# A change to a kernel

A Trainium2 kernel in raw Bass. Each change is traced through the code before it is run; then its result is given, and at the end why.

## The inputs

The reference program's inputs, by name, type and shape:

~~~text
L0_attn_x: float32 [16, 512, 128]
L0_attn_Wq: float32 [128, 128]
L0_attn_Wk: float32 [32, 128]
L0_attn_Wv: float32 [32, 128]
L0_attn_Wo: float32 [128, 128]
L0_attn_q_gain: float32 [16]
L0_attn_pair_mix: float32 [8, 2, 2]
L0_ffn_router_w: float32 [8, 128]
L0_ffn_w_gate: float32 [8, 256, 128]
L0_ffn_w_up: float32 [8, 256, 128]
L0_ffn_w_down: float32 [8, 128, 256]
~~~

## The kernel

This version passes the check below. Parts that the changes do not touch are left out, as marked.

~~~python
from contextlib import ExitStack
import concourse.bass as bass
import numpy as np
from concourse import mybir
F32 = mybir.dt.float32
F32R = mybir.dt.float32r
BF16 = mybir.dt.bfloat16
I32 = mybir.dt.int32
U32 = mybir.dt.uint32
ALU = mybir.AluOpType
ACT = mybir.ActivationFunctionType
AX = mybir.AxisListType
P = 128
SEQS, SEQ = 16, 512
DIM, HEADS, KV, HD = 128, 16, 4, 8
J = HEADS // KV
WIN = 32
CH = P // WIN
TPS = SEQ // P
NT = SEQS * TPS
TOK = SEQS * SEQ
QF, KF = HEADS * HD, KV * HD
RF = QF + KF
PF = 2 * RF + KF
EXP, FF = 8, 256
CAP = TOK + P
SLACK = EXP * (P - 1) // P
NB = 2 * NT + SLACK + 1
JITTER = 2.0 * 0.01
RT_OPS = 17
SPARE = 8
ROWS = EXP * CAP + SPARE * P
CELLS = SEQS * EXP
U = 8
RMS_EPS, LN_EPS = 1e-6, 1e-5
# ... lines 36 to 42 stand in the diff
class At:
    def __init__(self, i, c):
        self.i, self.c = i, c
    def live(self, n):
        return not isinstance(self.i, int) or 0 <= U * self.i + self.c < n
    @property
    def n(self):
        return self.i * U + self.c
    def mod(self, m):
        return self.c % m
    def per(self, m):
        return self.i * (U // m) + self.c // m
def wait(eng, sem, value):
    if not isinstance(value, int) or value > 0:
        eng.wait_ge(sem, value)
def apart(eng, passed):
    eng.sem_inc(passed, 1)
def run(eng, chain, per, q, at=0):
    count = [at]
    def link(ins):
        count[0] += 1
        ins.then_inc(chain, 1)
        eng.wait_ge(chain, q * per + count[0])
    return link
def steps(eng, total, pro, end, body):
    for s in range(pro):
        body(lambda lag, s=s: At(s // U, s % U - lag))
    with eng.Fori(pro // U, end // U) as i:
        for u in range(U):
            body(lambda lag, u=u: At(i, u - lag))
    for s in range(end, total):
        body(lambda lag, s=s: At(s // U, s % U - lag))
def kernel_body(nc, x, w_proj, rope, gain, wo_self, wo_pair, mix_self, mix_pair, w_router,
# ... lines 76 to 79 left out
    v_dram = nc.dram_tensor("v_rows", (TOK, KF), F32, kind="Internal").ap()
    x_v = x.rearrange("(t p) d -> p t d", p=P)
    out_v = out.rearrange("(t p) d -> p t d", p=P)
    with ExitStack() as ctx:
        def sb(name, shape, dt=F32):
            return ctx.enter_context(nc.sbuf_tensor(name, shape, dt))
        def sem(name):
            return ctx.enter_context(nc.semaphore(name))
        wp = sb("wp", [P, PF])
# ... lines 89 to 92 left out
        wor, wo = sb("wor", [P, DIM]), sb("wo", [P, DIM])
        wr = sb("wr", [P, EXP])
# ... lines 95 to 108 stand in the diff
        ln1, rs1, nb1 = sb("ln1", [P, 2, TPS]), sb("rs1", [P, 2, TPS]), sb("nb1", [P, 2, TPS])
        st2, mv2 = sb("st2", [P, TPS, 6]), sb("mv2", [P, 2, TPS, 2])
        ln2, rs2, nb2 = sb("ln2", [P, 2, TPS]), sb("rs2", [P, 2, TPS]), sb("nb2", [P, 2, TPS])
        xh, xhT = sb("xh", [P, 4, DIM]), sb("xhT", [P, 4, P])
        sq, ss = sb("sq", [P, 4, RF]), sb("ss", [P, 4, RF // HD])
        lnr, rr = sb("lnr", [P, 4, RF // HD]), sb("rr", [P, 4, RF // HD])
# ... lines 115 to 122 stand in the diff
        y, yT = sb("y", [P, 2, QF]), sb("yT", [P, 2, P])
        xn2, xn2T = sb("xn2", [P, 8, DIM]), sb("xn2T", [P, TPS, P])
        lg, dd = sb("lg", [P, TPS, EXP]), sb("dd", [P, 2, TPS, EXP])
        ab, ff = sb("ab", [P, TPS, EXP]), sb("ff", [P, 2, TPS, EXP])
        m12, ee = sb("m12", [P, 2, TPS]), sb("ee", [P, 2, TPS, EXP])
        iw, mi = sb("iw", [P, TPS, EXP]), sb("mi", [P, TPS])
        oh, ms = sb("oh", [P, 2, 2, TPS, EXP]), sb("ms", [P, TPS, EXP])
        keep, sums = sb("keep", [P, 2, TPS, EXP]), sb("sums", [P, 2, TPS])
        both = sb("both", [P, 2, TPS, EXP], BF16)
# ... lines 132 to 141 left out
        past = sb("past", [P, SEQS, 2 * TPS, 2 * EXP])
# ... lines 143 to 149 stand in the diff
        ga = sb("ga", [P, 8, 2, DIM])
        acc, oo = sb("acc", [P, 2, DIM]), sb("oo", [P, 4, DIM])
        chb = ctx.enter_context(nc.psum_tensor("chb", [P, CH, 512], F32))
        pp, pv, tp, pm = (ctx.enter_context(nc.psum_tensor(n, [P, 512], F32))
                          for n in ("pp", "pv", "tp", "pm"))
        tp16 = tp[0:2 * CH * KV, P:P + P // 2].bitcast(BF16)
        LG, PREF, TOT = P, P + TPS * EXP, P + 2 * TPS * EXP
        c_attn, c_moe, c_mem, c_tab, c_zero = (sem(n) for n in (
            "const_attn", "const_moe", "const_mem", "const_tab", "const_zero"))
        passed = sem("passed")
        x_in, v_saved, v_in = sem("x_in"), sem("v_saved"), sem("v_in")
        chain, rt_chain, rk_chain, tb_chain = (sem(n) for n in ("dve_chain", "rt_chain", "rk_chain", "tb_chain"))
        rec_ok, mh_ok, acc_ok = sem("rec_ok"), sem("mh_ok"), sem("acc_ok")
        ln1_stats, act_ln, rstd1, nb1_ok = sem("ln1_stats"), sem("act_ln"), sem("rstd1"), sem("nb1_ok")
        ln2_stats, rstd2, nb2_ok = sem("ln2_stats"), sem("rstd2"), sem("nb2_ok")
        xh_ok, tx_done, xhT_ok, proj_done = sem("xh_ok"), sem("tx_done"), sem("xhT_ok"), sem("proj_done")
        sq_ok, v_ok, t12_ok, ss_ok, rms_ok = (sem(n) for n in ("sq_ok", "v_ok", "t12_ok", "ss_ok", "rms_ok"))
        t3_ok, t4_ok, tr_ok, kprev_ok = sem("t3_ok"), sem("t4_ok"), sem("tr_ok"), sem("kprev_ok")
        kbd_ok, kbdr_ok, qr_ok, smax_done = sem("kbd_ok"), sem("kbdr_ok"), sem("qr_ok"), sem("smax_done")
        max_ok, mm_ok, tm_done, stm_ok = sem("max_ok"), sem("mm_ok"), sem("tm_done"), sem("stm_ok")
        st_done, exp_ok, pv_done, nd_ok, y_ok = (sem(n) for n in ("st_done", "exp_ok", "pv_done", "nd_ok", "y_ok"))
        ty_done, yT_ok, wo_done, x2_ok = sem("ty_done"), sem("yT_ok"), sem("wo_done"), sem("x2_ok")
        xn2_ok, tx2_done, xn2T_ok, lg_done = sem("xn2_ok"), sem("tx2_done"), sem("xn2T_ok"), sem("lg_done")
        lg_read, dd_ok, ee_ok, both_ok = sem("lg_read"), sem("dd_ok"), sem("ee_ok"), sem("both_ok")
        rank_done, rank_read, slot_ok = sem("rank_done"), sem("rank_read"), sem("slot_ok")
        scat = [sem(f"scattered{n}") for n in range(2)]
        cols_ok, colsT_done, tabs_ok, tail_ok, tail_in = (sem(n) for n in (
            "cols_ok", "colsT_done", "tabs_ok", "tail_ok", "tail_in"))
# ... lines 178 to 180 left out
        ht_done, hT_ok, dn_done, yb_ok = sem("ht_done"), sem("hT_ok"), sem("dn_done"), sem("yb_ok")
# ... lines 182 to 188 stand in the diff
        def _(sp):
# ... lines 190 to 226 left out
            sp.wait_ge(tail_in, EXP * 16)
            sp.wait_ge(c_zero, SPARE * 16)
            for n in range(2):
# ... lines 230 to 236 stand in the diff
                sp.dma_start(xb[:, b.mod(4), :], xs_dram[bass.ds(at, P), :])\
# ... lines 238 to 242 left out
            def slot(at, only=None):
                b = at(B_LOAD)
                if b.live(NB):
                    load(b)
                b = at(B_STORE)
                if b.live(NB):
                    store(b)
# ... lines 250 to 254 left out
            def turn(i, first=None, second=None):
                for u in range(U):
                    slot(lambda lag, u=u: At(i, u - lag))
                    if u == 2 and second is not None:
                        store_out(second * TPS + 2, 1)
                    if u == 6 and first is not None:
                        store_out(first * TPS, 0)
# ... lines 262 to 277 left out
        def _(act):
# ... lines 279 to 289 left out
            def step(at):
# ... lines 291 to 296 left out
                if t.live(NT):
                    r = t.mod(4)
                    act.wait_ge(ss_ok, t.n + 1)
                    nc.scalar.activation(lnr[:, r, :], ss[:, r, :], ACT.Ln, bias=HD * RMS_EPS).then_inc(act_ln, 1)
# ... lines 301 to 307 stand in the diff
                    if r > 0:
                        nc.scalar.copy(qk[0:WIN, r, RF:RF + KF], qk[P - WIN:P, r - 1, QF:RF])
                    for c in range(CH - 1):
# ... lines 311 to 320 stand in the diff
                    act.wait_ge(proj_done, t.n + 1)
                    wait(act, ss_ok, t.n - 3)
                    nc.scalar.activation(sq[:, t.mod(4), :], pp[:, 0:RF], ACT.Square).then_inc(sq_ok, 1)
# ... lines 324 to 327 left out
                if t.live(NT):
                    v, par = t.mod(4), t.mod(8) // 4
                    act.wait_ge(nb1_ok, t.per(4) + 1)
# ... lines 331 to 345 stand in the diff
                    if t.live(NT) and t.mod(4) == u:
                        par, q = t.mod(8) // 4, t.per(4)
                        act.wait_ge(stats, 2 * (q + 1))
                        nc.scalar.activation(ln[:, par, :], mv[:, par, :, 1], ACT.Ln, bias=LN_EPS).then_inc(done, 1)
                        act.wait_ge(done, 2 * q + 1)
                        nc.scalar.activation(rs[:, par, :], ln[:, par, :], ACT.Exp, scale=-0.5).then_inc(done, 1)
# ... lines 352 to 371 stand in the diff
                    act.wait_ge(nb2_ok, t.per(4) + 1)
                    wait(act, scat[par], t.per(8) * 2 * TPS * 16)
                    for v in range(TPS):
# ... lines 375 to 380 stand in the diff
                    wait(act, lg_done, t.per(4))
                    nc.scalar.copy(xn2T[:, :, :], tp[:, :].rearrange("p (v n) -> p v n", v=TPS)).then_inc(xn2T_ok, 1)
            act.wait_ge(c_mem, 1)
            steps(act, NT + L_SCAT + 1, PRO, NT, step)
            def slot(at):
                b = at(B_BT)
                if b.live(NB):
                    act.wait_ge(bt_done, b.n + 1)
                    wait(act, gu_done, b.n - 3)
                    nc.scalar.copy(xbT[:, b.mod(4), :], bt_ps[b.mod(2)][:, 0:P]).then_inc(xbT_ok, 1)
                b = at(B_HT)
                if b.live(NB):
                    act.wait_ge(ht_done, b.n + 1)
                    wait(act, dn_done, b.n - 3)
                    nc.scalar.copy(hT[:, b.mod(4), :], chb[:, 2 + b.mod(2), 0:FF]).then_inc(hT_ok, 1)
                b = at(B_GU)
                if b.live(NB):
                    act.wait_ge(gu_done, b.n + 1)
                    wait(act, h_ok, b.n - 1)
                    nc.scalar.activation(sil[:, b.mod(2), :], chb[:, b.mod(2), 0:FF], ACT.Silu).then_inc(sil_ok, 1)
# ... lines 401 to 403 left out
        def _(pe):
# ... lines 405 to 436 stand in the diff
                    m = both[:, t.mod(8) // 4, :, :]
# ... lines 438 to 444 left out
                    for v in range(TPS):
# ... lines 446 to 513 stand in the diff
                        for half in range(2):
                            for c in range(CH):
# ... lines 516 to 524 left out
                                last = nc.tensor.matmul(pv[c * WIN:(c + 1) * WIN, what * P:(what + 1) * P], lhs,
                                                        pT[:, t.mod(2), c, half * P:(half + 1) * P],
                                                        start=(half == 0), stop=(half == 1 or first),
                                                        tile_position=(0, c * WIN))
                    last.then_inc(pv_done, 1)
                t = at(L_TX2)
                if t.live(NT) and t.mod(4) == 3:
                    par = t.mod(8) // 4
                    pe.wait_ge(xn2_ok, t.per(4) + 1)
# ... lines 534 to 542 stand in the diff
                    pe.wait_ge(xn2T_ok, t.per(4) + 1)
                    if b.live(NT):
                        pe.wait_ge(x2_ok, b.n + 1)
                    for v in range(TPS):
# ... lines 547 to 552 stand in the diff
                last = nc.tensor.transpose(pm[0:1, n * P:(n + 1) * P], cols[:, n:n + 1], ident[:, :])
# ... lines 554 to 562 stand in the diff
                    pe.wait_ge(xbT_ok, b.n + 1)
                    wait(pe, h_ok, b.n - 1)
                    nc.tensor.matmul(chb[:, b.mod(2), :], xbT[:, b.mod(4), :], wgu[:, e, :],
                                     start=True, stop=True).then_inc(gu_done, 1)
                b = at(B_HT)
                if b.live(NB):
                    pe.wait_ge(h_ok, b.n + 1)
                    wait(pe, hT_ok, b.n - 1)
                    for k in range(2):
                        last = nc.tensor.transpose(chb[:, 2 + b.mod(2), k * P:(k + 1) * P],
                                                   h[:, b.mod(4), k * P:(k + 1) * P], ident[:, :])
                    last.then_inc(ht_done, 1)
                b = at(B_BT)
                if b.live(NB):
                    pe.wait_ge(xb_in[b.mod(4)], (b.per(4) + 1) * 16)
                    wait(pe, xbT_ok, b.n - 1)
                    nc.tensor.transpose(bt_ps[b.mod(2)][:, 0:P], xb[:, b.mod(4), :], ident[:, :]).then_inc(bt_done, 1)
                b = at(B_DN)
                if b.live(NB):
                    e = expert(b)
                    pe.wait_ge(hT_ok, b.n + 1)
                    wait(pe, yb_ok, b.n - 1)
                    for k in range(2):
# ... lines 586 to 592 stand in the diff
            nc.vector.memset(zero[:, :], 0.0).then_inc(chain, 1)
# ... lines 594 to 604 left out
            def stats(st, mv, t0, par, done, q):
                for v in range(TPS):
                    last = nc.vector.bn_stats(st[:, v, :], xa[:, t0 + v, :])
                last.then_inc(done, 1)
                dve.wait_ge(done, 2 * q + 1)
                apart(dve, passed)
                for v in range(TPS):
                    last = nc.vector.bn_aggr(mv[:, par, v, :], st[:, v, :])
                last.then_inc(done, 1)
# ... lines 614 to 620 stand in the diff
# ... lines 621 to 624 left out
                link(nc.vector.tensor_tensor(oh[:, par, k, :, :], iw[:, :, :], over_experts(mi[:, :]), ALU.is_equal))
# ... lines 626 to 634 stand in the diff
                link(nc.vector.tensor_reduce(m12[:, 0, :], lg[:, :, :], AX.X, ALU.max))
# ... lines 636 to 640 left out
                wait(dve, ee_ok, q)
                nc.vector.tensor_tensor(dd[:, 1, :, :], ms[:, :, :], over_experts(m12[:, 1, :]), ALU.subtract)\
# ... lines 643 to 648 stand in the diff
                                                    in1=dd[:, :, :, :], op0=ALU.mult, op1=ALU.add))
            def weigh(t):
                q, par = t.per(4), t.mod(8) // 4
                link = run(dve, rt_chain, RT_OPS, q, RT_OPS - 3)
                dve.wait_ge(ee_ok, q + 1)
                link(nc.vector.scalar_tensor_tensor(out=keep[:, :, :, :], in0=ff[:, :, :, :], scalar=0.0,
# ... lines 655 to 663 stand in the diff
                dve.wait_ge(rank_done, q + 1)
# ... lines 665 to 673 left out
# ... lines 674 to 679 stand in the diff
# ... lines 680 to 685 left out
                    nc.vector.tensor_tensor(y[:, t.mod(2), :].rearrange("p (h d) -> p h d", d=HD),
                                            nd[:, 0:P].rearrange("p (h d) -> p h d", d=HD),
                                            rec[:, :].unsqueeze(2).to_broadcast([P, HEADS, HD]), ALU.mult)\
                      .then_inc(y_ok, 1)
# ... lines 690 to 733 stand in the diff
# ... lines 734 to 746 left out
                for lag, u, mv, rs, nb, ready, done in ((1, 0, mv1, rs1, nb1, rstd1, nb1_ok),
                                                        (L_NB2, 3, mv2, rs2, nb2, rstd2, nb2_ok)):
                    t = at(lag)
                    if t.live(NT) and t.mod(4) == u:
                        par = t.mod(8) // 4
# ... lines 752 to 768 stand in the diff
# ... lines 769 to 803 left out
            link(nc.vector.scalar_tensor_tensor(out=low[0][:, EXP:CELLS], in0=nblk[:, 0:CELLS - EXP], scalar=0.0,
# ... lines 805 to 811 stand in the diff
            nc.vector.scalar_tensor_tensor(out=shifts_v[:, :, 0], in0=least[:, :], scalar=float(P), in1=first_slot,
# ... lines 813 to 820 left out
            def slot(at):
                b = at(B_GU)
                if b.live(NB):
                    dve.wait_ge(sil_ok, b.n + 1)
                    wait(dve, ht_done, b.n - 3)
                    nc.vector.tensor_tensor(h[:, b.mod(4), :], sil[:, b.mod(2), :], chb[:, b.mod(2), FF:2 * FF],
                                            ALU.mult).then_inc(h_ok, 1)
                b = at(B_DN)
                if b.live(NB):
                    dve.wait_ge(dn_done, b.n + 1)
                    wait(dve, yb_out[b.mod(4)], b.per(4) * 16)
                    nc.vector.tensor_copy(yb[:, b.mod(4), :], dn_ps[b.mod(2)][:, 0:DIM]).then_inc(yb_ok, 1)
# ... lines 833 to 842 left out
            def turn(i, m=None, half=0):
                for u in range(U):
                    slot(lambda lag, u=u: At(i, u - lag))
                    if m is not None and u % 2:
                        combine(m, half * TPS + u // 2)
# ... lines 848 to 865 left out
        def _(pool):
            def step(at):
# ... lines 868 to 879 stand in the diff
                    pool.wait_ge(t12_ok, t.n + 1)
                    nc.gpsimd.tensor_tensor(t3[:, r, :], t1[:, r, :], t2[:, r, :], ALU.add).then_inc(t3_ok, 1)
# ... lines 882 to 932 left out
    wq, wk, wv, wo = (a["L0_attn_" + n] for n in ("Wq", "Wk", "Wv", "Wo"))
# ... lines 934 to 946 left out
def _constants():
# ... lines 948 to 953 left out
    rope = np.stack([np.concatenate([np.tile(m, (1, HEADS)), np.tile(m, (1, KV)) * HD ** 0.5], 1)
# ... lines 955 to 960 stand in the diff
    smq[:WIN] = np.tile(np.eye(WIN), (1, J))
    smk[:WIN] = np.concatenate([np.tile(cur, (1, KV)), np.tile(old, (1, KV))], 1)
    stsel = np.zeros((P, CH, KV, WIN))
# ... lines 964 to 968 left out
    stmask[:WIN] = np.stack([np.tile(cur.T, (1, J)), np.tile(old.T, (1, J))], 1)
    cell_e = np.tile(np.arange(EXP), SEQS)
# ... lines 971 to 981 stand in the diff
        "stmask_in": stmask.astype(bfloat16),
# ... lines 983 to 1001 left out
~~~

## The check

Each version is built for the chip and then run in the instruction-level simulator with its race detector on. The run must end, and the outputs must be finite and agree with the reference within bounds. A version can fail by a data race, a semaphore race, a deadlock, NaN or inf, wrong values, a read of memory that it has not written, or a refusal by the build. The simulator fills memory that was never written with NaN and refuses most reads of bytes that still belong to an earlier tile.

## Change 1, to the kernel above

~~~diff
--- before.py
+++ after.py
@@ -36,7 +36,7 @@
 NEG = -1.7e38
 assert NB % U == 0 and KF == WIN and QF == P
 (L_XHAT, L_PROJ, L_RMS, L_TR, L_KBD, L_SMAX, L_ST, L_PV, L_OUT) = (2, 3, 4, 5, 6, 7, 8, 9, 10)
-(L_LN2, L_NB2, L_XN2, L_TX2, L_RT, L_RANK, L_SCAT) = (10, 11, 12, 13, 14, 15, 19)
+(L_WO, L_NB2, L_XN2, L_TX2, L_RT, L_RANK, L_SCAT) = (11, 12, 13, 14, 15, 16, 20)
 PRO = 24
 (B_LOAD, B_BT, B_GU, B_HT, B_DN, B_STORE) = (0, 2, 3, 4, 5, 6)
 C_FIRST = 4
@@ -95,14 +95,14 @@
         wgu = sb("wgu", [P, EXP, 2 * FF])
         wdn = sb("wdn", [P, EXP, 2, DIM])
         ident, ident16 = sb("ident", [P, P]), sb("ident16", [P, P], BF16)
-        kvmask = sb("kvmask", [P, KV, WIN])
+        kvmask = sb("kvmask", [P, 2, KV, WIN])
         oneblk = sb("oneblk", [P, KF])
         smq, smk = sb("smq", [P, P], BF16), sb("smk", [P, 2 * P], BF16)
         stsel = sb("stsel", [P, CH, P], BF16)
         stmov = sb("stmov", [P, 2, 2, P], BF16)
         tri = sb("tri", [P, 2, P], BF16)
         region = sb("region", [P, EXP])
-        cells = sb("cells", [P, 2 * CELLS + 2 + EXP])
+        cells = sb("cells", [P, 2 * CELLS + 2 + EXP + NB])
         zero = sb("zero", [P, DIM])
         xa = sb("xa", [P, NT, DIM])
         st1, mv1 = sb("st1", [P, TPS, 6]), sb("mv1", [P, 2, TPS, 2])
@@ -115,8 +115,8 @@
         t1, t2, t3, t4 = (sb(f"t{n}", [P, 4, RF]) for n in range(1, 5))
         vtok, vext = sb("vtok", [P, 8, KF]), sb("vext", [P, 8, CH, KF])
         qk = sb("qk", [P, 4, QF + 2 * KF])
-        kbd = sb("kbd", [P, 4, 2, KV, WIN])
-        kbdr, qr = sb("kbdr", [P, 4, 2, KV, WIN], F32R), sb("qr", [P, 4, QF], F32R)
+        kbd = sb("kbd", [P, 4, 2, 2, KV, WIN])
+        kbdr, qr = sb("kbdr", [P, 4, 2, 2, KV, WIN], F32R), sb("qr", [P, 4, QF], F32R)
         mx, mm = sb("mx", [P, 2, CH * KV]), sb("mm", [P, 2, 2, CH * KV], BF16)
         pT = sb("pT", [P, 2, CH, 2 * P])
         nd, rec = sb("nd", [P, 2 * P]), sb("rec", [P, HEADS])
@@ -143,7 +143,9 @@
         row_all = sb("row_all", [P, NT, 2], U32)
         off, delta = sb("off", [P, CELLS + 1]), sb("delta", [P, CELLS])
         ind, cols = sb("ind", [P, 4, CELLS]), sb("cols", [P, 4])
-        tabs, tail = sb("tabs", [1, 4, P], I32), sb("tail", [1, EXP], I32)
+        tabs, tail = sb("tabs", [1, 2 * P], I32), sb("tail", [1, EXP], I32)
+        digits, packed = sb("digits", [1, NB // U, U]), sb("packed", [1, NB // U], I32)
+        summed = sb("summed", [1, NB // U])
         xb, xbT = sb("xb", [P, 4, DIM]), sb("xbT", [P, 4, P])
         sil, h, hT = sb("sil", [P, 2, FF]), sb("h", [P, 4, FF]), sb("hT", [P, 4, FF])
         yb = sb("yb", [P, 4, DIM])
@@ -182,7 +184,6 @@
         limits_ok, row_chain, comb_ok = sem("limits_ok"), sem("row_chain"), sem("comb_ok")
         gath = [sem(f"gathered{n}") for n in range(2 * TPS)]
         stored = [sem(f"stored{n}") for n in range(2)]
-        tabs_flat = tabs[:, :, :].rearrange("a b c -> a (b c)")
         bt_ps, dn_ps = (tp, pm), (pp, pv)
         block = ctx.enter_context(nc.Block())
         @block.sync
@@ -230,7 +231,7 @@
                 sp.wait_ge(scat[n], NT * 16)
             sp.wait_ge(tabs_ok, 1)
             def addr(b):
-                return sp.value_load(tabs_flat[0:1, bass.ds(b, 1)], min_val=0, max_val=ROWS - P)
+                return sp.value_load(tabs[0:1, bass.ds(b, 1)], min_val=0, max_val=ROWS - P)
             def load(b):
                 at = addr(b.n)
                 wait(sp, bt_done, b.n - 3)
@@ -301,7 +302,7 @@
                     act.wait_ge(act_ln, t.n + 1)
                     wait(act, t4_ok, t.n - 3)
                     nc.scalar.activation(rr[:, r, :], lnr[:, r, :], ACT.Exp, scale=-0.5).then_inc(rms_ok, 1)
-                t = at(L_TR)
+                t = at(L_KBD)
                 if t.live(NT):
                     r = t.mod(4)
                     act.wait_ge(tr_ok, t.n + 1)
@@ -311,10 +312,8 @@
                         last = nc.scalar.copy(qk[(c + 1) * WIN:(c + 2) * WIN, r, RF:RF + KF],
                                               qk[c * WIN:(c + 1) * WIN, r, QF:RF])
                     last.then_inc(kprev_ok, 1)
-                t = at(L_KBD)
-                if t.live(NT):
-                    act.wait_ge(tr_ok, t.n + 1)
-                    wait(act, smax_done, t.n - 3)
+                if t.live(NT):
+                    wait(act, smax_done, 2 * t.n - 6)
                     nc.scalar.copy(qr[:, t.mod(4), :], qk[:, t.mod(4), 0:QF]).then_inc(qr_ok, 1)
                 t = at(L_PROJ)
                 if t.live(NT):
@@ -331,15 +330,10 @@
                     wait(act, tx_done, t.n - 3)
                     nc.scalar.activation(xh[:, v, :], xa[:, t.n, :], ACT.Identity, scale=rs1[:, par, v:v + 1],
                                          bias=nb1[:, par, v:v + 1]).then_inc(xh_ok, 1)
-                t = at(L_OUT)
-                if t.live(NT):
-                    act.wait_ge(ty_done, t.n + 1)
-                    wait(act, wo_done, t.n - 1)
-                    nc.scalar.copy(yT[:, t.mod(2), :], tp[:, 2 * P:3 * P]).then_inc(yT_ok, 1)
-                t = at(L_RT)
-                if t.live(NT) and t.mod(4) == 3:
-                    act.wait_ge(dd_ok, t.per(4) + 1)
-                    nc.scalar.activation(ee[:, :, :, :], dd[:, :, :, :], ACT.Exp).then_inc(ee_ok, 1)
+                t = at(L_KBD)
+                if t.live(NT):
+                    act.wait_ge(kbd_ok, t.n + 1)
+                    nc.scalar.copy(kbdr[:, t.mod(4), :, :, :, :], kbd[:, t.mod(4), :, :, :, :]).then_inc(kbdr_ok, 1)
                 for lag, u, stats, mv, ln, rs, done in ((1, 0, ln1_stats, mv1, ln1, rs1, rstd1),
                                                         (L_NB2, 3, ln2_stats, mv2, ln2, rs2, rstd2)):
                     t = at(lag)
@@ -352,20 +346,27 @@
                 t = at(L_ST)
                 if t.live(NT):
                     r = t.mod(2)
-                    act.wait_ge(st_done, t.n + 1)
                     wait(act, pv_done, t.n - 1)
-                    if t.mod(4) == 0:
-                        nc.scalar.activation(pT[:, r, 0, 0:P], chb[:, 0, 0:P], ACT.Exp)
-                        nc.scalar.activation(pT[:, r, 1, :], chb[:, 1, 0:2 * P], ACT.Exp)
-                    else:
-                        nc.scalar.activation(pT[:, r, 0:2, :], chb[:, 0:2, 0:2 * P], ACT.Exp)
-                    nc.scalar.activation(pT[:, r, 2:4, :], chb[:, 2:4, 0:2 * P], ACT.Exp).then_inc(exp_ok, 1)
+                    for half in range(2):
+                        act.wait_ge(st_done, 2 * t.n + half + 1)
+                        if t.mod(4) == 0 and half == 0:
+                            nc.scalar.activation(pT[:, r, 0, 0:P], chb[:, 0, 0:P], ACT.Exp)
+                            last = nc.scalar.activation(pT[:, r, 1, :], chb[:, 1, 0:2 * P], ACT.Exp)
+                        else:
+                            two = slice(2 * half, 2 * half + 2)
+                            last = nc.scalar.activation(pT[:, r, two, :], chb[:, two, 0:2 * P], ACT.Exp)
+                        last.then_inc(exp_ok, 1)
                 t = at(L_SMAX)
                 if t.live(NT):
                     act.wait_ge(tm_done, t.n + 1)
-                    wait(act, st_done, t.n - 1)
+                    wait(act, st_done, 2 * t.n - 2)
                     nc.scalar.copy(stmov[0:2 * CH * KV, t.mod(2), :, :],
                                    tp16.unsqueeze(1).to_broadcast([2 * CH * KV, 2, P])).then_inc(stm_ok, 1)
+                t = at(L_OUT)
+                if t.live(NT):
+                    act.wait_ge(ty_done, t.n + 1)
+                    wait(act, wo_done, t.n - 1)
+                    nc.scalar.copy(yT[:, t.mod(2), :], tp[:, 2 * P:3 * P]).then_inc(yT_ok, 1)
                 t = at(L_XN2)
                 if t.live(NT) and t.mod(4) == 3:
                     par = t.mod(8) // 4
@@ -375,6 +376,10 @@
                         last = nc.scalar.activation(xn2[:, TPS * par + v, :], xa[:, t.n - 3 + v, :], ACT.Identity,
                                                     scale=rs2[:, par, v:v + 1], bias=nb2[:, par, v:v + 1])
                     last.then_inc(xn2_ok, 1)
+                t = at(L_RT)
+                if t.live(NT) and t.mod(4) == 3:
+                    act.wait_ge(dd_ok, t.per(4) + 1)
+                    nc.scalar.activation(ee[:, :, :, :], dd[:, :, :, :], ACT.Exp).then_inc(ee_ok, 1)
                 t = at(L_TX2)
                 if t.live(NT) and t.mod(4) == 3:
                     act.wait_ge(tx2_done, t.per(4) + 1)
@@ -405,32 +410,75 @@
             pe.wait_ge(c_attn, 20 * 16)
             pe.wait_ge(c_mem, 3)
             def step(at):
+                t = at(L_SMAX)
+                if t.live(NT):
+                    r = t.mod(4)
+                    pe.wait_ge(kbdr_ok, t.n + 1)
+                    pe.wait_ge(qr_ok, t.n + 1)
+                    for pair in range(2):
+                        wait(pe, exp_ok, 2 * t.n - 1 + pair)
+                        rows = slice(pair * 2 * WIN, (pair + 1) * 2 * WIN)
+                        both_chunks = [(c, P if r == 0 and c == 0 else 2 * P) for c in (2 * pair, 2 * pair + 1)]
+                        for c, w in both_chunks:
+                            nc.tensor.matmul(chb[:, c, 0:w], smq[:, :], smk[:, 0:w], start=True, stop=False)
+                        for c, w in both_chunks:
+                            k = kbdr[rows, r, c % 2, :, :, :].rearrange("p a b c -> p (a b c)")
+                            last = nc.tensor.matmul(chb[:, c, 0:w], qr[rows, r, :], k[:, 0:w],
+                                                    start=False, stop=True)
+                        last.then_inc(smax_done, 1)
                 t = at(L_PROJ)
                 if t.live(NT):
                     pe.wait_ge(xh_ok, t.n + 1)
+                    b = at(L_OUT + 1)
+                    if b.live(NT):
+                        pe.wait_ge(yT_ok, b.n + 1)
                     b = at(L_SMAX + 1)
                     if b.live(NT):
                         pe.wait_ge(stm_ok, b.n + 1)
                     nc.tensor.transpose(tp[:, 0:P], xh[:, t.mod(4), :], ident[:, :]).then_inc(tx_done, 1)
-                t = at(L_SMAX)
+                t = at(L_WO)
+                if t.live(NT):
+                    pe.wait_ge(yT_ok, t.n + 1)
+                    b = at(L_RANK + 1)
+                    if b.live(NT) and b.mod(4) == 3:
+                        pe.wait_ge(rank_read, b.per(4) + 1)
+                    b = at(L_RT)
+                    if b.live(NT) and b.mod(4) == 3:
+                        pe.wait_ge(lg_read, b.per(4) + 1)
+                    nc.tensor.matmul(pm[:, 0:DIM], yT[:, t.mod(2), :], wo[:, :], start=True, stop=True)\
+                      .then_inc(wo_done, 1)
+                t = at(L_PROJ)
+                if t.live(NT):
+                    pe.wait_ge(xhT_ok, t.n + 1)
+                    wait(pe, t12_ok, t.n)
+                    nc.tensor.matmul(pp[:, 0:PF], xhT[:, t.mod(4), :], wp[:, :], start=True, stop=True)\
+                      .then_inc(proj_done, 1)
+                t = at(L_ST)
                 if t.live(NT):
                     r = t.mod(4)
-                    pe.wait_ge(kbdr_ok, t.n + 1)
-                    pe.wait_ge(qr_ok, t.n + 1)
-                    wait(pe, exp_ok, t.n - 1)
-                    width = [P if r == 0 and c == 0 else 2 * P for c in range(CH)]
-                    for c in range(CH):
-                        nc.tensor.matmul(chb[:, c, 0:width[c]], smq[:, :], smk[:, 0:width[c]], start=True, stop=False)
-                    for c in range(CH):
-                        rows = slice(c * WIN, (c + 1) * WIN)
-                        k = kbdr[rows, r, :, :, :].rearrange("p a b c -> p (a b c)")
-                        last = nc.tensor.matmul(chb[:, c, 0:width[c]], qr[rows, r, :], k[:, 0:width[c]],
-                                                start=False, stop=True)
-                    last.then_inc(smax_done, 1)
+                    pe.wait_ge(stm_ok, t.n + 1)
+                    mov = stmov[:, t.mod(2), :, :].rearrange("p a b -> p (a b)")
+                    k = kbd[:, r, :, :, :, :].rearrange("p n a b c -> p n a (b c)")
+                    for pair in range(2):
+                        b = at(L_SMAX)
+                        if b.live(NT):
+                            pe.wait_ge(max_ok, 2 * b.n + pair + 1)
+                        else:
+                            wait(pe, exp_ok, 2 * t.n - 1 + pair)
+                        rows = slice(pair * 2 * WIN, (pair + 1) * 2 * WIN)
+                        both_chunks = [(c, 1 if r == 0 and c == 0 else 2) for c in (2 * pair, 2 * pair + 1)]
+                        for c, halves in both_chunks:
+                            nc.tensor.matmul(chb[:, c, 0:halves * P], stsel[:, c, :], mov[:, 0:halves * P],
+                                             start=True, stop=False)
+                        for c, halves in both_chunks:
+                            for half in range(halves):
+                                last = nc.tensor.matmul(chb[:, c, half * P:(half + 1) * P], k[rows, c % 2, half, :],
+                                                        qk[rows, r, 0:QF], start=False, stop=(half == halves - 1))
+                        last.then_inc(st_done, 1)
                 t = at(L_RANK)
                 if t.live(NT) and t.mod(4) == 3:
                     pe.wait_ge(both_ok, t.per(4) + 1)
-                    b = at(L_OUT + 1)
+                    b = at(L_WO)
                     if b.live(NT):
                         pe.wait_ge(x2_ok, b.n + 1)
                     pref = pm[:, PREF:PREF + TPS * EXP].rearrange("p (v e) -> p v e", v=TPS)
@@ -446,68 +494,22 @@
                         last = nc.tensor.matmul(pm[:, TOT:TOT + EXP], tri[:, 1, :], m[:, v, :], start=False,
                                                 stop=(v == TPS - 1), skip_group_check=True)
                     last.then_inc(rank_done, 1)
-                t = at(L_PROJ)
-                if t.live(NT):
-                    pe.wait_ge(xhT_ok, t.n + 1)
-                    wait(pe, t12_ok, t.n)
-                    nc.tensor.matmul(pp[:, 0:PF], xhT[:, t.mod(4), :], wp[:, :], start=True, stop=True)\
-                      .then_inc(proj_done, 1)
-                t = at(L_OUT)
-                if t.live(NT):
-                    pe.wait_ge(y_ok, t.n + 1)
+                t = at(L_SMAX)
+                if t.live(NT):
+                    pe.wait_ge(mm_ok, t.n + 1)
                     b = at(L_PROJ)
                     if b.live(NT):
                         pe.wait_ge(xhT_ok, b.n + 1)
                     else:
-                        b = at(L_SMAX + 1)
+                        b = at(L_OUT + 1)
                         if b.live(NT):
-                            pe.wait_ge(stm_ok, b.n + 1)
-                    nc.tensor.transpose(tp[:, 2 * P:3 * P], y[:, t.mod(2), :], ident[:, :]).then_inc(ty_done, 1)
-                t = at(L_ST)
-                if t.live(NT):
-                    r = t.mod(4)
-                    pe.wait_ge(stm_ok, t.n + 1)
-                    pe.wait_ge(kbd_ok, t.n + 1)
-                    b = at(L_SMAX)
-                    if b.live(NT):
-                        pe.wait_ge(max_ok, b.n + 1)
-                    mov = stmov[:, t.mod(2), :, :].rearrange("p a b -> p (a b)")
-                    k = kbd[:, r, :, :, :].rearrange("p a b c -> p a (b c)")
-                    for c in range(CH):
-                        w = P if r == 0 and c == 0 else 2 * P
-                        nc.tensor.matmul(chb[:, c, 0:w], stsel[:, c, :], mov[:, 0:w], start=True, stop=False)
-                    for half in range(2):
-                        for c in range(CH):
-                            if half == 1 and c == 0 and r == 0:
-                                continue
-                            rows = slice(c * WIN, (c + 1) * WIN)
-                            last = nc.tensor.matmul(chb[:, c, half * P:(half + 1) * P], k[rows, half, :],
-                                                    qk[rows, r, 0:QF], start=False,
-                                                    stop=(half == 1 or (c == 0 and r == 0)))
-                    last.then_inc(st_done, 1)
-                t = at(L_OUT)
-                if t.live(NT):
-                    pe.wait_ge(yT_ok, t.n + 1)
-                    b = at(L_RANK)
-                    if b.live(NT) and b.mod(4) == 3:
-                        pe.wait_ge(rank_read, b.per(4) + 1)
-                    b = at(L_RT)
-                    if b.live(NT) and b.mod(4) == 3:
-                        pe.wait_ge(lg_read, b.per(4) + 1)
-                    nc.tensor.matmul(pm[:, 0:DIM], yT[:, t.mod(2), :], wo[:, :], start=True, stop=True)\
-                      .then_inc(wo_done, 1)
-                t = at(L_SMAX)
-                if t.live(NT):
-                    pe.wait_ge(mm_ok, t.n + 1)
-                    b = at(L_OUT)
-                    if b.live(NT):
-                        pe.wait_ge(yT_ok, b.n + 1)
+                            pe.wait_ge(yT_ok, b.n + 1)
                     nc.tensor.transpose(tp16, mm[:, t.mod(2), :, :].rearrange("p a b -> p (a b)"), ident16[:, :])\
                       .then_inc(tm_done, 1)
                 t = at(L_PV)
                 if t.live(NT):
                     r = t.mod(8)
-                    pe.wait_ge(exp_ok, t.n + 1)
+                    pe.wait_ge(exp_ok, 2 * t.n + 2)
                     pe.wait_ge(v_in, (t.per(4) + 1) * KV * 16)
                     wait(pe, nd_ok, t.n)
                     for what in range(2):
@@ -534,9 +536,10 @@
                     b = at(L_SMAX)
                     if b.live(NT):
                         pe.wait_ge(stm_ok, b.n + 1)
-                    b = at(L_OUT)
+                    b = at(L_OUT + 1)
                     if b.live(NT):
                         pe.wait_ge(yT_ok, b.n + 1)
+                    b = at(L_WO)
                     for v in range(TPS):
                         last = nc.tensor.transpose(tp[:, v * P:(v + 1) * P], xn2[:, TPS * par + v, :], ident[:, :])
                     last.then_inc(tx2_done, 1)
@@ -547,6 +550,19 @@
                         last = nc.tensor.matmul(pm[:, LG + v * EXP:LG + (v + 1) * EXP], xn2T[:, v, :], wr[:, :],
                                                 start=True, stop=True)
                     last.then_inc(lg_done, 1)
+                t = at(L_OUT)
+                if t.live(NT):
+                    pe.wait_ge(y_ok, t.n + 1)
+                    b = at(L_SMAX)
+                    if b.live(NT):
+                        pe.wait_ge(stm_ok, b.n + 1)
+                    b = at(L_TX2)
+                    if b.live(NT) and b.mod(4) == 3:
+                        pe.wait_ge(xn2T_ok, b.per(4) + 1)
+                    b = at(L_OUT + 1)
+                    if b.live(NT):
+                        pe.wait_ge(yT_ok, b.n + 1)
+                    nc.tensor.transpose(tp[:, 2 * P:3 * P], y[:, t.mod(2), :], ident[:, :]).then_inc(ty_done, 1)
             steps(pe, NT + L_SCAT + 1, PRO, NT, step)
             pe.wait_ge(cols_ok, 1)
             for n in range(4):
@@ -554,9 +570,11 @@
             last.then_inc(colsT_done, 1)
             pe.wait_ge(tabs_ok, 1)
             pe.wait_ge(c_moe, 32)
-            def expert(b):
-                return pe.value_load(tabs_flat[0:1, bass.ds(b.n + 2 * P, 1)], min_val=0, max_val=EXP - 1)
-            def slot(at):
+            def experts(i):
+                return pe.value_load(packed[0:1, bass.ds(i, 1)], min_val=0, max_val=EXP ** U - 1)
+            def slot(at, words):
+                def expert(b):
+                    return words[b.c // U] // EXP ** b.mod(U) % EXP
                 b = at(B_GU)
                 if b.live(NB):
                     e = expert(b)
@@ -586,7 +604,13 @@
                         last = nc.tensor.matmul(dn_ps[b.mod(2)][:, 0:DIM], hT[:, b.mod(4), k * P:(k + 1) * P],
                                                 wdn[:, e, k, :], start=(k == 0), stop=(k == 1))
                     last.then_inc(dn_done, 1)
-            steps(pe, NB + B_STORE, U, NB, slot)
+            def turn(i, words, upto=U):
+                for u in range(upto):
+                    slot(lambda lag, u=u: At(i, u - lag), words)
+            turn(0, {0: experts(0)})
+            with pe.Fori(1, NB // U) as i:
+                turn(i, {-1: experts(i - 1), 0: experts(i)})
+            turn(NB // U, {-1: experts(NB // U - 1)}, B_STORE)
         @block.vector
         def _(dve):
             nc.vector.memset(qk[:, :, :], 0.0).then_inc(chain, 1)
@@ -614,7 +638,8 @@
             first_slot = cells[:, 0:CELLS]
             step_expert = cells[:, CELLS:2 * CELLS]
             block_no = cells[:, 2 * CELLS:2 * CELLS + 2]
-            order = cells[:, 2 * CELLS + 2:]
+            powers = cells[0:1, 2 * CELLS + 2 + EXP:]
+            order = cells[:, 2 * CELLS + 2:2 * CELLS + 2 + EXP]
             def over_experts(a):
                 return a.unsqueeze(2).to_broadcast([P, TPS, EXP])
             def one_hot(link, k, par):
@@ -626,9 +651,6 @@
             def choose(t):
                 q, par = t.per(4), t.mod(8) // 4
                 link = run(dve, rt_chain, RT_OPS, q)
-                dve.wait_ge(lg_done, q + 1)
-                nc.vector.tensor_copy(lg[:, :, :].rearrange("p v e -> p (v e)"), pm[:, LG:LG + TPS * EXP])\
-                  .then_inc(lg_read, 1)
                 dve.wait_ge(lg_read, q + 1)
                 link(nc.vector.scalar_tensor_tensor(out=ab[:, :, :], in0=lg[:, :, :], scalar=-1.0,
                                                     in1=lg[:, :, :], op0=ALU.mult, op1=ALU.max))
@@ -643,6 +665,9 @@
                   .then_inc(dd_ok, 1)
                 dve.wait_ge(dd_ok, q + 1)
                 one_hot(link, 1, par)
+                wait(dve, rank_done, q - 1)
+                nc.vector.tensor_tensor(both[:, par, :, :], oh[:, par, 0, :, :], oh[:, par, 1, :, :], ALU.add)\
+                  .then_inc(both_ok, 1)
                 for k in range(2):
                     link(nc.vector.tensor_tensor(ff[:, k, :, :], ab[:, :, :], over_experts(m12[:, k, :]), ALU.max))
                 link(nc.vector.scalar_tensor_tensor(out=ff[:, :, :, :], in0=ff[:, :, :, :], scalar=JITTER,
@@ -655,9 +680,6 @@
                                                     in1=ee[:, :, :, :], op0=ALU.is_ge, op1=ALU.mult))
                 link(nc.vector.tensor_reduce(sums[:, :, :], keep[:, :, :, :], AX.X, ALU.add))
                 link(nc.vector.reciprocal(w12[:, bass.ds(t.n - 3, TPS), :].rearrange("p v k -> p k v"), sums[:, :, :]))
-                wait(dve, rank_done, q - 1)
-                nc.vector.tensor_tensor(both[:, par, :, :], oh[:, par, 0, :, :], oh[:, par, 1, :, :], ALU.add)\
-                  .then_inc(both_ok, 1)
             def slots(t):
                 q, par = t.per(4), t.mod(8) // 4
                 link = run(dve, rk_chain, 3, q)
@@ -674,6 +696,42 @@
                 wait(dve, scat[par], t.per(8) * 2 * TPS * 16)
                 nc.vector.tensor_copy(slot_r[:, par, :, :], slotf[:, :, :]).then_inc(slot_ok, 1)
             def step(at):
+                t = at(L_RT)
+                if t.live(NT) and t.mod(4) == 3:
+                    dve.wait_ge(lg_done, t.per(4) + 1)
+                    wait(dve, rt_chain, t.per(4) * RT_OPS)
+                    nc.vector.tensor_copy(lg[:, :, :].rearrange("p v e -> p (v e)"), pm[:, LG:LG + TPS * EXP])\
+                      .then_inc(lg_read, 1)
+                t = at(L_SMAX)
+                if t.live(NT):
+                    r = t.mod(2)
+                    def chunk_max(c0, c1, halves):
+                        src = chb[:, c0:c1, 0:halves * P].rearrange("p c (h g k) -> p c g h k", h=halves, g=KV)
+                        dst = mx[:, r, c0 * KV:c1 * KV].rearrange("p (c g) -> p c g", g=KV)
+                        return nc.vector.tensor_reduce(dst, src, AX.XY, ALU.max)
+                    dve.wait_ge(smax_done, 2 * t.n + 1)
+                    if t.mod(4) == 0:
+                        chunk_max(0, 1, 1)
+                        chunk_max(1, 2, 2).then_inc(max_ok, 1)
+                    else:
+                        chunk_max(0, 2, 2).then_inc(max_ok, 1)
+                    dve.wait_ge(smax_done, 2 * t.n + 2)
+                    chunk_max(2, 4, 2).then_inc(max_ok, 1)
+                    dve.wait_ge(max_ok, 2 * t.n + 2)
+                    wait(dve, tm_done, t.n - 1)
+                    nc.vector.tensor_scalar(mm[:, r, 0, :], mx[:, r, :], -1.0, None, ALU.mult).then_inc(mh_ok, 1)
+                    dve.wait_ge(mh_ok, t.n + 1)
+                    nc.vector.scalar_tensor_tensor(out=mm[:, r, 1, :], in0=mx[:, r, :], scalar=-1.0,
+                                                   in1=mm[:, r, 0, :], op0=ALU.mult, op1=ALU.subtract)\
+                      .then_inc(mm_ok, 1)
+                t = at(L_WO)
+                if t.live(NT):
+                    dve.wait_ge(wo_done, t.n + 1)
+                    nc.vector.tensor_tensor(xa[:, t.n, :], xa[:, t.n, :], pm[:, 0:DIM], ALU.add).then_inc(x2_ok, 1)
+                    if t.mod(4) == 3:
+                        dve.wait_ge(x2_ok, t.n + 1)
+                        apart(dve, passed)
+                        stats(st2, mv2, t.n - 3, t.mod(8) // 4, ln2_stats, t.per(4))
                 t = at(L_OUT)
                 if t.live(NT):
                     dve.wait_ge(pv_done, t.n + 1)
@@ -690,44 +748,16 @@
                 t = at(L_RT)
                 if t.live(NT) and t.mod(4) == 3:
                     choose(t)
-                t = at(L_SMAX)
-                if t.live(NT):
-                    r = t.mod(2)
-                    dve.wait_ge(smax_done, t.n + 1)
-                    def chunk_max(c0, c1, halves):
-                        src = chb[:, c0:c1, 0:halves * P].rearrange("p c (h g k) -> p c g h k", h=halves, g=KV)
-                        dst = mx[:, r, c0 * KV:c1 * KV].rearrange("p (c g) -> p c g", g=KV)
-                        return nc.vector.tensor_reduce(dst, src, AX.XY, ALU.max)
-                    if t.mod(4) == 0:
-                        chunk_max(0, 1, 1)
-                        chunk_max(1, 2, 2)
-                    else:
-                        chunk_max(0, 2, 2)
-                    chunk_max(2, 4, 2).then_inc(max_ok, 1)
-                    dve.wait_ge(max_ok, t.n + 1)
-                    wait(dve, tm_done, t.n - 1)
-                    nc.vector.tensor_scalar(mm[:, r, 0, :], mx[:, r, :], -1.0, None, ALU.mult).then_inc(mh_ok, 1)
-                    dve.wait_ge(mh_ok, t.n + 1)
-                    nc.vector.scalar_tensor_tensor(out=mm[:, r, 1, :], in0=mx[:, r, :], scalar=-1.0,
-                                                   in1=mm[:, r, 0, :], op0=ALU.mult, op1=ALU.subtract)\
-                      .then_inc(mm_ok, 1)
                 t = at(L_RANK)
                 if t.live(NT) and t.mod(4) == 3:
+                    weigh(t)
                     slots(t)
                 t = at(L_TR)
                 if t.live(NT):
                     dve.wait_ge(t4_ok, t.n + 1)
-                    wait(dve, st_done, t.n - 3)
+                    wait(dve, st_done, 2 * t.n - 6)
                     wait(dve, kprev_ok, t.n - 2)
                     nc.vector.transpose(qk[:, t.mod(4), 0:RF], t4[:, t.mod(4), :]).then_inc(tr_ok, 1)
-                t = at(L_KBD)
-                if t.live(NT):
-                    dve.wait_ge(kprev_ok, t.n + 1)
-                    nc.vector.tensor_tensor(
-                        kbd[:, t.mod(4), :, :, :],
-                        qk[:, t.mod(4), QF:QF + 2 * KF].rearrange("p (h k) -> p h k", h=2).unsqueeze(2)
-                        .to_broadcast([P, 2, KV, WIN]),
-                        kvmask[:, :, :].unsqueeze(1).to_broadcast([P, 2, KV, WIN]), ALU.mult).then_inc(kbd_ok, 1)
                 t = at(L_PROJ)
                 if t.live(NT):
                     r = t.mod(4)
@@ -752,17 +782,6 @@
                         dve.wait_ge(ready, 2 * (t.per(4) + 1))
                         nc.vector.scalar_tensor_tensor(out=nb[:, par, :], in0=mv[:, par, :, 0], scalar=-1.0,
                                                        in1=rs[:, par, :], op0=ALU.mult, op1=ALU.mult).then_inc(done, 1)
-                t = at(L_OUT)
-                if t.live(NT):
-                    dve.wait_ge(wo_done, t.n + 1)
-                    nc.vector.tensor_tensor(xa[:, t.n, :], xa[:, t.n, :], pm[:, 0:DIM], ALU.add).then_inc(x2_ok, 1)
-                    if t.mod(4) == 3:
-                        dve.wait_ge(x2_ok, t.n + 1)
-                        apart(dve, passed)
-                        stats(st2, mv2, t.n - 3, t.mod(8) // 4, ln2_stats, t.per(4))
-                t = at(L_RT)
-                if t.live(NT) and t.mod(4) == 3:
-                    weigh(t)
             steps(dve, NT + L_SCAT + 1, PRO, NT, step)
             link = run(dve, tb_chain, 0, 0)
             nc.vector.tensor_copy(tail[0:1, :], base[0:1, SEQS, :]).then_inc(tail_ok, 1)
@@ -805,7 +824,11 @@
                                                 in1=cnt[:, 0:CELLS - EXP], op0=ALU.is_gt, op1=ALU.mult))
             least = running(low[0], (low[1], low[0]), EXP, ALU.min)
             dve.wait_ge(colsT_done, 1)
-            nc.vector.tensor_copy(tabs_flat[0:1, :], pm[0:1, :]).then_inc(tabs_ok, 1)
+            nc.vector.tensor_copy(tabs[0:1, :], pm[0:1, 0:2 * P])
+            link(nc.vector.tensor_tensor(digits[0:1, :, :].rearrange("p i u -> p (i u)"), pm[0:1, 2 * P:2 * P + NB],
+                                         powers, ALU.mult))
+            link(nc.vector.tensor_reduce(summed[0:1, :], digits[0:1, :, :], AX.X, ALU.add))
+            nc.vector.tensor_copy(packed[0:1, :], summed[0:1, :]).then_inc(tabs_ok, 1)
             limits_v, shifts_v = (a[:, :, :].rearrange("p g (e n) -> p (g e) n", n=2) for a in (limits, shifts))
             nc.vector.tensor_copy(limits_v[:, :, 0], first_slot)
             nc.vector.tensor_copy(limits_v[:, :, 1], start[:, :])
@@ -868,12 +891,14 @@
                 t = at(L_KBD)
                 if t.live(NT):
                     pool.wait_ge(kprev_ok, t.n + 1)
-                    wait(pool, smax_done, t.n - 3)
-                    nc.gpsimd.tensor_tensor(
-                        kbdr[:, t.mod(4), :, :, :],
-                        qk[:, t.mod(4), QF:QF + 2 * KF].rearrange("p (h k) -> p h k", h=2).unsqueeze(2)
-                        .to_broadcast([P, 2, KV, WIN]),
-                        kvmask[:, :, :].unsqueeze(1).to_broadcast([P, 2, KV, WIN]), ALU.mult).then_inc(kbdr_ok, 1)
+                    wait(pool, st_done, 2 * t.n - 6)
+                    for par in range(2):
+                        last = nc.gpsimd.tensor_tensor(
+                            kbd[:, t.mod(4), par, :, :, :],
+                            qk[:, t.mod(4), QF:QF + 2 * KF].rearrange("p (h k) -> p h k", h=2).unsqueeze(2)
+                            .to_broadcast([P, 2, KV, WIN]),
+                            kvmask[:, par, :, :].unsqueeze(1).to_broadcast([P, 2, KV, WIN]), ALU.mult)
+                    last.then_inc(kbd_ok, 1)
                 t = at(L_RMS)
                 if t.live(NT):
                     r = t.mod(4)
@@ -955,6 +980,8 @@
                      for m in (cos, sin)], 1).astype(f)
     own = np.arange(KF) // HD
     kv = (own[:, None] == np.arange(KV)[None, :]).astype(f)
+    parity = np.arange(P)[:, None] // WIN % 2 == np.arange(2)[None, :]
+    spread = parity[:, :, None] * np.tile(kv, (CH, 1))[:, None, :]
     q, k = np.arange(WIN)[:, None], np.arange(WIN)[None, :]
     cur, old = np.where(k <= q, 0, NEG), np.where(k > q, 0, NEG)
     smq, smk = np.zeros((P, P)), np.zeros((P, 2 * P))
@@ -971,11 +998,12 @@
     step_e = np.append(cell_e[1:] - cell_e[:-1], 0)
     cells = np.concatenate([np.broadcast_to(cell_e * CAP, (P, CELLS)), np.broadcast_to(step_e, (P, CELLS)),
                             np.arange(P)[:, None], P + np.arange(P)[:, None],
-                            np.broadcast_to(EXP - np.arange(EXP), (P, EXP))], 1)
+                            np.broadcast_to(EXP - np.arange(EXP), (P, EXP)),
+                            np.broadcast_to(float(EXP) ** (np.arange(NB) % U), (P, NB))], 1)
     return {
         "rope": rope.reshape(TPS, P, 2, RF).transpose(1, 0, 2, 3),
         "ident_in": np.eye(P, dtype=f), "ident16_in": np.eye(P).astype(bfloat16),
-        "kvmask_in": np.broadcast_to(np.tile(kv, (CH, 1))[:, :, None], (P, KV, WIN)).astype(f),
+        "kvmask_in": np.broadcast_to(spread[:, :, :, None], (P, 2, KV, WIN)).astype(f),
         "oneblk_in": np.repeat(np.repeat(np.eye(KV), WIN, 0), HD, 1).astype(f),
         "smq_in": smq.astype(bfloat16), "smk_in": smk.astype(bfloat16),
         "stsel_in": stsel.reshape(P, CH, P).astype(bfloat16),
~~~

### Trace

1. The hunks in order:
- Lags: `L_WO` = 11 is new; `L_NB2` to `L_SCAT` move one later (12, 13, 14, 15, 16, 20).
- SBUF: `kvmask`, `kbd`, `kbdr` gain a parity axis; `cells` grows by NB; `tabs` becomes [1, 2P]; `digits`, `packed`, `summed` are new; `tabs_flat` goes.
- SP: `addr` reads `tabs`.
- ScalarE: the `kprev_ok` copies move to `L_KBD`; the `qr` copy waits `smax_done` at 2t−6; a new `kbd` to `kbdr` copy; the Exp of `chb` is split in halves (`st_done`, `exp_ok` count two per tile); the `yT` and `ee` blocks move later.
- TensorE: the order becomes SMAX, tx, WO, proj, ST, RANK, tm, PV, TX2, ty; SMAX and ST work on pairs of `chb` banks with 64 rows; experts come from `packed`.
- VectorE: the `lg` copy, the maxima (two `max_ok` per tile) and the `xa` add move up; `both` moves into `choose`; `weigh` moves to `L_RANK`; the `kbd` product goes; the table is packed.
- GpSimd writes `kbd`, waits `st_done`, increments `kbd_ok`.
- Host constants: `spread`, powers of EXP.

2. Shapes and space. SLACK = 8·127 // 128 = 7, NB = 128 + 7 + 1 = 136, and 136 % 8 = 0 satisfies the assert. `kbd` and `kbdr` go from 4 KiB to 8 KiB per partition each; the rest adds about 1.5 KiB. The total cannot be formed from the printed lines and the growth is small. PSUM is unchanged at 4 + 4 banks. The declarations of `kvmask_in` and the `cells` input are left out.

3. New operands. `rows` is 0:64 or 64:128 for both `qr` and `kbdr`, so both start on the same partition, 0 or 64. Pair 0 writes banks 0 and 1, pair 1 banks 2 and 3, so the two row tiles do not meet in a bank within a block. The `digits` product takes one PSUM input, `pm[0:1, 256:392]`, and one SBUF input, `powers`, of 136 elements each. GpSimd touches only SBUF. The largest packed word is 8^8 − 1 = 2^24 − 1, exact in fp32. In `turn`, lags run to 5, so `b.c // U` is −1 or 0; `turn(0, ...)` has only live c ≥ 0 and the last turn only live c < 0, and each key is in its dictionary. Whether `//` and `%` lower on a loaded value depends on the builder; the Trainium skill does not say.

4. `kbd` and `kbdr`. GpSimd writes slot t mod 4 after `kprev_ok` ≥ t+1 and `st_done` ≥ 2t−6. Tile t−4 finishes ST at count 2(t−4)+2 = 2t−6, so the number fits. ScalarE copies after `act.wait_ge(kbd_ok, t.n + 1)`, and earlier in the same step it ran `wait(act, smax_done, 2 * t.n - 6)`, which covers the TensorE read of the old `kbdr` slot. ST lost its `kbd_ok` wait; `pe.wait_ge(kbdr_ok, t.n + 1)` one step earlier stands behind `kbd_ok`, and that chain closes it.

5. The doubled counter `exp_ok` in SMAX. ScalarE increments once per half, so tile m, half h brings the count to 2m + h + 1. SMAX of tile t runs in step t+7. The last contents of `chb` before it come from ST in step t+6, which is tile t−2. The old line `wait(pe, exp_ok, t.n - 1)` meant exactly tile t−2. The matching doubled value would be 2(t−2) + pair + 1 = 2t − 3 + pair. The new line is `wait(pe, exp_ok, 2 * t.n - 1 + pair)`, which is tile t−1, half `pair`. Can tile t−1 have been through Exp by then?
- Step 7, t = 0: values −1 and 0, integers in the prologue (7 < PRO = 24), skipped by `wait`. SMAX of tile 0 issues; `smax_done` reaches 2.
- Step 8, t = 1, pair 0: the value is 1, so TensorE waits for `exp_ok` ≥ 1.
- The first increment of `exp_ok` follows `act.wait_ge(st_done, 2 * t.n + half + 1)` for tile 0, that is `st_done` ≥ 1.
- `st_done` is incremented only in TensorE's `L_ST` block. Tile 0 is there in step 0 + 8 = 8, and that block stands after the SMAX block in `step`.

TensorE is held in front of the only instructions that could raise `st_done`; ScalarE is held on `st_done` and never raises `exp_ok`. The cycle is closed in step 8 on every schedule. The same expression in the `else` branch of ST is right there, since ST of tile t follows Exp of tile t−1.

6. Anything before that point? In step 7 VectorE reads banks 0 and 1 after `smax_done` ≥ 1 while TensorE writes banks 2 and 3, then reads those after `smax_done` ≥ 2: different banks each time. For tile 0, chunk 0 is written and reduced over P columns only. The tm transpose into `tp16` waits `mm_ok` and `xhT_ok` of the current projection. The tx transpose in step 8 lies behind the blocked wait. `qr` lost its own `tr_ok` wait, but the `kprev_ok` block just above waits `tr_ok` ≥ t+1 for the same t. The printed lines order each of these accesses.

7. The bank `tp` and the moved `yT` copy. ScalarE's order is now stm copy, `yT` copy (waits `ty_done` ≥ t+1), `xn2`, `ee`, `xn2T` copy. TensorE's order is TX2 transposes, `pe.wait_ge(xn2T_ok, t.per(4) + 1)`, the `lg` matmuls, and only then the ty transpose. In step 17, TX2 has tile 3 and `L_OUT` has tile 7. ScalarE waits `ty_done` ≥ 8; TensorE waits `xn2T_ok` ≥ 1 before it issues that transpose; the `xn2T` copy stands behind the blocked `yT` copy. This is a second cycle, nine steps after the first and hidden by it.

8. The remaining places. The `lg` copy waits `rt_chain` ≥ q·17, which needs `weigh` of group q−1; that ran at lag 16, three steps earlier. WO waits `rank_read` and `lg_read` before writing `pm`, and RANK waits `x2_ok` for the `L_WO` tile. PV waits `exp_ok` ≥ 2t+2, both halves of tile t. VectorE's transpose waits `st_done` ≥ 2t−6 and ScalarE's stm copy 2t−2, tiles t−4 and t−2, both consistent. The table packing comes after the attention loop and is not reached.

9. Weighing. The wait on `exp_ok` in SMAX is one tile too far ahead and blocks TensorE against ScalarE in step 8, on every schedule. The `ty_done` and `xn2T_ok` cycle in step 17 is equally certain but later, and of the same kind. A refusal of the register arithmetic at build would come first, yet nothing printed shows one. The forecast is a deadlock at SMAX of tile 1.

Verdict before the run: it deadlocks (chance of passing: 2 in 100).

### Result

The version deadlocked.

~~~text
DeadlockException: Deadlock detected!
simulate(): machine quiescent with 28 timeline(s) still parked — deadlock:
  core 0 I-1290: parked on SemWait { wait: SyncWait { sync_type: semaphore, id: 124, ant_name: Some("tx_done"), wait_mode: sem_ge_imm, wait_value: Some(6), wait_reg: None }, receive_overhead_ns: 4 }
  core 0 I-2947: parked on SemWait { wait: SyncWait { sync_type: semaphore, id: 145, ant_name: Some("exp_ok"), wait_mode: sem_ge_imm, wait_value: Some(1), wait_reg: None }, receive_overhead_ns: 29 }
  core 0 I-5937: parked on SemWait { wait: SyncWait { sync_type: semaphore, id: 139, ant_name: Some("smax_done"), wait_mode: sem_ge_imm, wait_value: Some(3), wait_reg: None }, receive_overhead_ns: 7 }
[cut]
~~~

## Trying a fix

Step 5 found it: `exp_ok` ≥ 1 is TensorE's SMAX wait for tile 1, `smax_done` ≥ 3 VectorE's for the same tile. SMAX needs tile t−2's half, 2t−3+pair. Step 7's cycle would follow; ScalarE's `yT` copy must come after its `xn2T` copy, matching TensorE.

~~~diff
--- before.py
+++ after.py
@@ -363,9 +363,4 @@
                     nc.scalar.copy(stmov[0:2 * CH * KV, t.mod(2), :, :],
                                    tp16.unsqueeze(1).to_broadcast([2 * CH * KV, 2, P])).then_inc(stm_ok, 1)
-                t = at(L_OUT)
-                if t.live(NT):
-                    act.wait_ge(ty_done, t.n + 1)
-                    wait(act, wo_done, t.n - 1)
-                    nc.scalar.copy(yT[:, t.mod(2), :], tp[:, 2 * P:3 * P]).then_inc(yT_ok, 1)
                 t = at(L_XN2)
                 if t.live(NT) and t.mod(4) == 3:
@@ -386,4 +381,9 @@
                     wait(act, lg_done, t.per(4))
                     nc.scalar.copy(xn2T[:, :, :], tp[:, :].rearrange("p (v n) -> p v n", v=TPS)).then_inc(xn2T_ok, 1)
+                t = at(L_OUT)
+                if t.live(NT):
+                    act.wait_ge(ty_done, t.n + 1)
+                    wait(act, wo_done, t.n - 1)
+                    nc.scalar.copy(yT[:, t.mod(2), :], tp[:, 2 * P:3 * P]).then_inc(yT_ok, 1)
             act.wait_ge(c_mem, 1)
             steps(act, NT + L_SCAT + 1, PRO, NT, step)
@@ -417,5 +417,5 @@
                     pe.wait_ge(qr_ok, t.n + 1)
                     for pair in range(2):
-                        wait(pe, exp_ok, 2 * t.n - 1 + pair)
+                        wait(pe, exp_ok, 2 * t.n - 3 + pair)
                         rows = slice(pair * 2 * WIN, (pair + 1) * 2 * WIN)
                         both_chunks = [(c, P if r == 0 and c == 0 else 2 * P) for c in (2 * pair, 2 * pair + 1)]
~~~

SMAX of tile t now waits only for Exp of tile t−2, issued one step earlier, so each bank is still read before it is overwritten. The `yT` copy ends ScalarE's step as the ty transpose ends TensorE's; `xn2T_ok` no longer stands behind it, and the next tx transpose still waits for `yT_ok`. No count or space changes. The remaining risk is a fault in later or left-out lines, above all the table packing, which has not yet run. Chance of passing: 83 in 100.

The patched version passed the check.

The attention loop now ends and the table packing runs, with outputs within bounds; a chip did not run the patched version. The patch cures the `exp_ok` fault. No run tested the `yT` move alone. It also puts that copy behind `xn2` and `ee` in their steps. The forecast's "waits only for Exp of tile t−2" omits SMAX's waits on `kbdr_ok` and `qr_ok`.

## Why change 1 failed

The rule comes from the code: an engine cannot wait for a count that depends on its own later instructions. With one increment per tile, the kernel before the change had `wait(pe, exp_ok, t.n - 1)`, which asked for a tile whose ST block TensorE had already passed.

The second rule, read from the code and not shown by a run, is that where one engine waits for the other's read of a first hand-over before it makes a second, the other engine must take the two in that order. Before the change, TensorE's `ty_done` transpose stood ahead of TX2, and ScalarE's `yT` copy ahead of its `xn2T` copy.

A chip would hang too: the Trainium skill's "Debugging Trainium Hangs" names unsatisfiable semaphore waits as a cause.

The trace in hindsight. Step 5 decided it. One detail there likely does not hold: it says ScalarE is held on `st_done`, but the printed part of the message shows no such wait. ScalarE likely stopped earlier in step 8, on `tx_done` 6 in left-out lines, a count that the same blocked TensorE wait withholds. Step 2's "about 1.5 KiB" is off: the additions come to 1,736 bytes and `tabs` shrinks by 1,024, which leaves 712. Step 7's cycle was never reached in a run; the patched version does not have it, since the `yT` copy now follows the `xn2T` copy. The build was accepted, which settles step 3's doubt on `//` and `%` of a loaded value and step 2's unformed space total. Step 2 rested on left-out declarations, and step 8's `RT_OPS` count on partly left-out lines.

To carry over. When a semaphore goes from one increment per tile to two, convert each wait by naming the tile it meant, and check on the first trip whose wait is not skipped that the producer does not depend on a later block of the waiting engine. When blocks are reordered within a step, compare the order of the waits on both engines of each hand-over.
